# A change to a kernel

A Trainium2 kernel in raw Bass. Each change is traced through the code before it is run; then its result is given, and at the end why.

## The inputs

From the reference program:

~~~python
kernel_name = 'mk_xattn_ffn_d1_seqx_r8_d59c8d'
~~~

The reference program's inputs, by name, type and shape:

~~~text
x: float32 [64, 64, 256]
ctx_1024: float32 [64, 64, 128]
fside_BxSx2_0: float32 [64, 64, 2]
L0_xattn_Wq: float32 [256, 256]
L0_xattn_Wkv: float32 [128, 512]
L0_xattn_Wout: float32 [256, 256]
L0_xattn_bout: float32 [256]
L0_ffn_Wg: float32 [8, 256]
L0_ffn_W1: float32 [8, 176, 256]
L0_ffn_W2: float32 [8, 176, 256]
L0_ffn_W3: float32 [8, 256, 176]
~~~

## The kernel

This version passes the check below. Parts that the changes do not touch are left out, as marked.

~~~python
import math
from contextlib import ExitStack
import numpy as np
import concourse.bass as bass
from concourse import mybir
P = 128
ALU = mybir.AluOpType
ACT = mybir.ActivationFunctionType
F32 = mybir.dt.float32
FR = mybir.dt.float32r
BF16 = mybir.dt.bfloat16
I32 = mybir.dt.int32
U32 = mybir.dt.uint32
AX_X = mybir.AxisListType.X
MAGIC = 1.5 * 2.0 ** 23
EPS = 1e-5
class Turn:
    def __init__(self, i, c, u=2):
        self.i, self.c, self.u = i, c, u
    def plus(self, d):
        return Turn(self.i, self.c + d, self.u)
    def times(self, m, d=0):
        return self.i * (self.u * m) + (self.c * m + d)
# ... lines 24 to 26 left out
    def slot(self, ring):
        return self.c % ring
    def round(self, ring):
        return self.i * (self.u // ring) + self.c // ring
# ... lines 31 to 38 left out
    def within(self, end):
        return not isinstance(self.i, int) or 0 <= self.n < end
def xattn_ffn_kernel(nc, x, ctx_in, pos, Wq, Wkv, Wout, bout, Wg, W1, W2, W3, out):
    B, N, D = x.shape
    CD = ctx_in.shape[2]
    E, H, _ = W1.shape
    TOKENS = B * N
    T = TOKENS // P
    KC = D // P
    HEADS, HD = 32, 8
    RG = 4
    GH = 4
    GW = GH * HD
    TR = 4
    SCALE = float(np.float32(1.0) / np.sqrt(np.float32(HD)))
    HA = 96
    HB = H - HA
    OVER = HA - HB
# ... lines 57 to 62 stand in the diff
    x_rows = x.rearrange("b n d -> (b n) d")
    ctx_rows = ctx_in.rearrange("b n d -> (b n) d")
# ... lines 65 to 68 left out
    with ExitStack() as es:
        def sb(name, shape, dt=F32):
            return es.enter_context(nc.sbuf_tensor(name, shape, dt))
# ... lines 72 to 104 stand in the diff
        seen = sb("seen", [P, E], BF16)
# ... lines 106 to 112 stand in the diff
        mask32 = sb("mask32", [P, 32])
        mask = sb("mask", [P, GH])
        ones_pair = sb("ones_pair", [P, 2, 32])
        bout_sb = sb("bout_sb", [P, D])
# ... lines 117 to 119 left out
        cos_t = sb("cos_t", [P, T, 4])
        sin_t = sb("sin_t", [P, T, 2, 4])
        iota_e = sb("iota_e", [P, E])
        iota_ei = sb("iota_ei", [P, E], I32)
        region = sb("region", [P, E])
        dest_i = sb("dest_i", [P, T, 2], I32)
        dest = sb("dest", [P, T, 2])
# ... lines 127 to 138 stand in the diff
        w3_raw = sb("w3_raw", [P, KC, E, H])
        w3_hi = sb("w3_hi", [HA, E, 2, D], FR)
        cntf = sb("cntf", [1, E])
# ... lines 142 to 160 left out
        wdiff = sb("wdiff", [P, T])
# ... lines 162 to 164 left out
        with ExitStack() as attention:
            def early(name, shape):
                return attention.enter_context(nc.sbuf_tensor(name, shape, F32))
            late = early("late", [P, 6144])
            mid = early("mid", [P, 4096])
            xT = early("xT", [P, TR, 3 * P])
# ... lines 171 to 176 left out
        rope_b, rot = mid[:, 3072:3584], mid[:, 3584:4096]
# ... lines 178 to 186 left out
        w_in = sem("w_in")
# ... lines 188 to 195 left out
        rope_tables = sem("rope_tables")
        wt_done = sem("wt_done")
# ... lines 198 to 218 stand in the diff
        spare_in = sem("spare_in")
        cnt_done, cnt_i_done, tab_step, row_done, pad_in, pad2_in = (
            sem(s) for s in ("cnt_done", "cnt_i_done", "tab_step", "row_done", "pad_in", "pad2_in"))
# ... lines 222 to 228 left out
        wdiff_done, wexp_done, wtop_done = sem("wdiff_done"), sem("wexp_done"), sem("wtop_done")
        wg_done, wg_sb, w3_zero = sem("wg_done"), sem("wg_sb"), sem("w3_zero")
# ... lines 231 to 243 stand in the diff
        y_half = rope_a[:].rearrange("p (a d) -> p a d", a=2)
        def weight_bank(n):
# ... lines 246 to 259 left out
        def is_first(t, ahead):
            return isinstance(t.i, int) and t.c == -ahead
# ... lines 262 to 271 left out
        def wait_past(eng, semaphore, value):
            if not (isinstance(value, int) and value <= 0):
                eng.wait_ge(semaphore, value)
        def pipeline(body):
            def do(stage, t, *args):
                if t.within(T):
                    stage(t, *args)
            for c in range(-6, T + 4):
                body(do, Turn(0, c, TR))
        def blocks(eng, body, after, prepare=None):
            def do(stage, b):
                if b.within(NBLK):
                    stage(b)
# ... lines 285 to 311 left out
        def upto(value):
            return min(value, T) if isinstance(value, int) else value
# ... lines 314 to 316 left out
        def _(sp):
            def load_tile(t):
                wait_past(sp, xb_done, t.n - 1)
                wait_past(sp, xT_done, t.n - 1)
# ... lines 321 to 333 stand in the diff
                if c == 4:
                    sp.dma_start(w12b[:], W1[:, P:H, :].rearrange("e h d -> h e d")).then_inc(wf1_in, 16)
# ... lines 336 to 366 left out
            def load_block(b):
# ... lines 368 to 371 left out
                row = sp.value_load(row_i[0:1, bass.ds(b.n, 1)], min_val=0, max_val=E * RC + (SPARE - 1) * P)
# ... lines 373 to 390 left out
        def _(pool):
# ... lines 392 to 406 left out
            nc.gpsimd.iota(dest_i[:], [[P, T], [TOKENS, 2]], base=0, channel_multiplier=1).then_inc(pool_const, 1)
            nc.gpsimd.iota(iota_ei[:], [[1, E]], base=0, channel_multiplier=0).then_inc(pool_const, 1)
# ... lines 409 to 448 stand in the diff
                for c in range(KC):
                    nc.gpsimd.tensor_tensor(
                        km[:, c], kqT[:, t.par, KC + c].rearrange("p (b k) -> p b k", b=2).unsqueeze(2).broadcast_to(
                            [P, 2, GH, N]),
                        mask[:].unsqueeze(1).unsqueeze(3).broadcast_to([P, 2, GH, N]), ALU.mult).then_inc(km_done, 1)
            def scatter(t):
                pool.wait_ge(slot_done, t.n + 1)
                pool.wait_ge(x2c_done, t.n + 1)
                pool.wait_ge(rank_done, upto(t.n + 2))
                for k in range(2):
                    nc.gpsimd.indirect_dma_start(
                        routed[:, :], bass.IndirectOffsetOnAxis(ap=slots[:, t.slot(TR), k:k + 1], axis=0),
# ... lines 461 to 473 stand in the diff
                wait_past(pool, y_out[b.slot(RB)], b.round(RB) * 16)
# ... lines 475 to 493 left out
        def _(dve):
            V = nc.vector
            def stats_of_x(t):
                dve.wait_ge(in_tile[t.par], t.half * 32 + 32)
                wait_past(dve, mv1_done, t.n)
# ... lines 499 to 521 stand in the diff
                    V.tensor_reduce(negmax[:, t.par, 16 * half:16 * half + 16],
                                    ps_s[:, 1024 * half:1024 * half + 1024].rearrange("p (h k) -> p h k", k=N),
                                    AX_X, ALU.max, negate=True).then_inc(max_done, 1)
            def invert_sums(t):
                dve.wait_ge(pv_done, t.times(2, 2))
                wait_past(dve, norm_done, t.n)
                V.reciprocal(rden[:], ps_nd[:, D:2 * D]).then_inc(rden_done, 1)
            def normalise_attn(t):
                dve.wait_ge(rden_done, t.n + 1)
                wait_past(dve, out_done, t.n)
                V.tensor_tensor(attnT[:], ps_nd[:, 0:D], rden[:], ALU.mult).then_inc(norm_done, 1)
            def row(t):
                return xres[:, bass.ds(t.n, 1), :].rearrange("p a d -> p (a d)")
# ... lines 535 to 557 stand in the diff
                                idx8[:, 0:2].unsqueeze(2).broadcast_to([P, 2, E]), ALU.is_equal).then_inc(route_step, 1)
            def join_choices(t):
                dve.wait_ge(route_step, t.times(4, 3))
                wait_past(dve, rank_done, t.n)
                V.tensor_tensor(chosen[:], onehot[:, 0, :], onehot[:, 1, :], ALU.add).then_inc(top_done, 1)
# ... lines 563 to 569 stand in the diff
                V.tensor_tensor(place2[:], onehot[:], place[:].unsqueeze(1).broadcast_to([P, 2, E]), ALU.mult)\
                    .then_inc(route_step, 1)
            def set_slots(t):
                dve.wait_ge(route_step, t.times(4, 4))
                with nc.allow_low_precision(reason="sums of one row number and zeros"):
                    V.tensor_reduce(slots[:, t.slot(TR), :], place2[:], AX_X, ALU.add).then_inc(slot_done, 1)
            steps = [0]
            def step(ins):
                steps[0] += 1
                ins.then_inc(dve_step, 1)
                dve.wait_ge(dve_step, steps[0])
# ... lines 581 to 589 left out
            dve.wait_ge(pool_const, N_POOL_CONST)
            V.tensor_reduce(mask[:], mask32[:].rearrange("p (a h) -> p h a", h=GH), AX_X, ALU.add)\
                .then_inc(dve_const, 1)
            step(V.tensor_copy(iota_e[:], iota_ei[:]))
            V.tensor_scalar(region[:], iota_e[:], float(RC), None, ALU.mult).then_inc(dve_const, 1)
# ... lines 595 to 600 stand in the diff
                        for i in range(2):
                            ins = V.tensor_copy(
                                into.rearrange("p (c r i x m) -> p c r i x m", c=2, r=RG, i=2, m=4)[:, c, :, i]
                                .rearrange("p r (y z) m -> p r y z m", y=2),
                                raw.rearrange("p (r y c z m i) -> p r y c z m i", r=RG, y=2, c=2, z=2, i=2)[
# ... lines 606 to 612 stand in the diff
                    .then_inc(wqk_ready, 1)
# ... lines 614 to 625 left out
            def split_weights(which):
                for n in which:
                    if n == 0:
                        dve.wait_ge(pv_done, 2 * T)
                    dve.wait_ge(wt_hi, n + 1)
                    hi, lo, ps = weight_copy(n)
# ... lines 632 to 650 stand in the diff
                do(mean_of_x, t.plus(5))
                if is_first(t, 5):
# ... lines 653 to 656 left out
            dve.wait_ge(cnt_done, 1)
            tabs = [0]
            def tab(ins):
# ... lines 660 to 666 stand in the diff
            tab(V.tensor_scalar(nblk2[:], nblk[:], MAGIC, None, ALU.subtract))
            V.tensor_scalar(skip[:], nblk2[:], -float(P), float(RC), ALU.mult, ALU.add)
# ... lines 669 to 673 left out
            tab(V.tensor_reduce(blk_first[:], ended_n[:], AX_X, ALU.add))
            tab(V.scalar_tensor_tensor(blk_row[:], jrow[:], float(P), blk_first[:], ALU.mult, ALU.add))
# ... lines 676 to 682 stand in the diff
                V.tensor_tensor(gated[:, b.par, :], act_h[:, b.par, :], ps_h[b.par][:, H:2 * H], ALU.mult)\
# ... lines 684 to 728 left out
        def _(act):
            S = nc.scalar
            def copy_xT(t):
                act.wait_ge(xT_done, t.n + 1)
                wait_past(act, v_done, t.n - TR + 1)
                S.activation(xT[:, t.slot(TR)], ps_tr[:, 0:3 * P], ACT.Copy).then_inc(xT_sb, 1)
            def copy_v(t):
                act.wait_ge(v_done, t.n + 1)
                wait_past(act, pv_done, t.times(2, -2))
                for c in range(2):
# ... lines 739 to 745 stand in the diff
                act.wait_ge(kqT_done, t.n + 1)
                wait_past(act, st_done, t.times(2, -3))
                S.activation(kqT[:, t.par].rearrange("p x n -> p (x n)"), ps_tr[:], ACT.Copy).then_inc(kqT_sb, 1)
            def mask_queries(t):
                act.wait_ge(kqT_sb, t.n + 1)
                wait_past(act, st_done, t.times(2, -3))
                for h in range(GH):
                    ins = S.activation(qm[:, t.par, :, :, h, :],
                                       kqT[:, t.par, 0:KC].rearrange("p c (b k) -> p c b k", b=2), ACT.Copy,
                                       scale=mask[:, h:h + 1])
                ins.then_inc(qm_done, 1)
            def copy_mT(t):
                act.wait_ge(mT_done, t.n + 1)
                wait_past(act, ms_in, t.times(16 * RG, -16 * RG))
                S.activation(mT[:, t.par, :], ps_tr[0:HEADS, 0:P], ACT.Copy).then_inc(mT_sb, 1)
            def exponential(t, half):
                act.wait_ge(st_done, t.times(2, half + 1))
                wait_past(act, pv_done, t.times(2, half - 1))
# ... lines 764 to 782 stand in the diff
                for n in which:
                    act.wait_ge(wt_done, n + 1)
                    hi, _, ps = weight_copy(n)
                    S.activation(hi, ps, ACT.Copy).then_inc(wt_hi, 1)
            def sines():
                act.wait_ge(rope_tables, 1)
                af = ang[:].rearrange("p a t c h -> p a t (c h)")
                S.activation(sin_t[:, :, 0, :], af[:, 0], ACT.Sin, scale=-1.0).then_inc(rope_tables, 1)
                S.activation(sin_t[:, :, 1, :], af[:, 0], ACT.Sin).then_inc(rope_tables, 1)
# ... lines 792 to 803 stand in the diff
                weights(t, 0)
# ... lines 805 to 808 left out
                weights(t, 1)
# ... lines 810 to 816 stand in the diff
            pad_experts(act, E // 2, pad2_in)
# ... lines 818 to 846 left out
        def _(pe):
            M = nc.tensor
            def transpose_x(t):
                pe.wait_ge(xn_done, t.n + 1)
                pe.wait_ge(in_tile[t.par], t.half * 32 + 32)
                wait_past(pe, xT_sb, t.n)
                wait_past(pe, kqT_sb, t.n - 1)
# ... lines 854 to 874 stand in the diff
            def transpose_kq(t):
                pe.wait_ge(rot_done, t.n + 1)
                pe.wait_ge(xT_sb, upto(t.n + 2))
                wait_past(pe, mT_sb, t.n)
# ... lines 879 to 892 left out
            def transpose_max(t):
# ... lines 894 to 900 stand in the diff
                pe.wait_ge(max_done, upto2(t.times(2, 4)))
# ... lines 902 to 910 left out
                for r in range(RG):
                    row = slice(32 * r, 32 * r + 1)
# ... lines 913 to 917 left out
                        ins.then_inc(st_done, 1)
# ... lines 919 to 927 stand in the diff
                        for j in range(4):
# ... lines 929 to 932 left out
                for q in range(2):
                    for j in range(4):
                        r, y = 2 * c + j // 2, j % 2
                        ins = M.matmul(ps_nd[32 * j:32 * j + 32, D + c * P:D + (c + 1) * P], ones_pair[:, q, :],
                                       probs[:, r, :, 2 * y + q, :], start=(q == 0), stop=(q == 1))
# ... lines 938 to 969 stand in the diff
                for n in which:
                    kind, e, c = weight_bank(n)
                    if n == 0:
                        pe.wait_ge(exp_done, 2 * T)
# ... lines 974 to 986 left out
                    else:
                        M.transpose(ps[:, 0:P], w12a[:, e, c * P:(c + 1) * P], ident[:])
                        ins = M.transpose(ps[:, P:H], w12b[:, e, c * P:(c + 1) * P], ident[0:H - P, 0:H - P])
# ... lines 990 to 1026 stand in the diff
                for c in range(KC):
                    ins = M.transpose(ps_tr[:, c * P:(c + 1) * P], xb[:, b.slot(RB), c * P:(c + 1) * P], ident[:])
# ... lines 1029 to 1094 left out
~~~

## The check

Each version is built for the chip and then run in the instruction-level simulator with its race detector on. The run must end, and the outputs must be finite and agree with the reference within bounds. A version can fail by a data race, a semaphore race, a deadlock, NaN or inf, wrong values, a read of memory that it has not written, or a refusal by the build. The simulator fills memory that was never written with NaN and refuses most reads of bytes that still belong to an earlier tile. The race detector takes semaphore waits and drains, with what follows from them, as order. Queue order serves between TensorE's matmuls and transposes, except in the row-tile case below; on another engine it does not order a compute instruction's write after an earlier compute instruction's read, whatever the distance. It also counts as data races, when nothing orders them, two engines on one PSUM bank and 32-partition quadrant, reads included; two matmuls from different row tiles of one tiling mode into one bank and quadrant; and two Pool instructions in which different Q7 cores both read or both write the same 16 partitions, the cores being counted from each operand's start partition. A wait on an engine's compute instruction covers its earlier compute instructions. Most reads of SBUF or PSUM bytes last written under another tensor's name are refused, padding included.

## Change 1, to the kernel above

~~~diff
--- before.py
+++ after.py
@@ -57,6 +57,7 @@
     RC = TOKENS + P
     NBLK = 2 * TOKENS // P + E - 1
     SPARE = E - 1
+    NPAIR = T + 6
     RW = D + 1
     NOWHERE = 1 << 20
     assert N == 64 and P == 2 * N and T % 8 == 0 and CD == P and D == 2 * P
@@ -72,33 +73,37 @@
         def sem(name):
             return es.enter_context(nc.semaphore(name))
         ps_s = es.enter_context(nc.psum_tensor("logit_banks", [P, RG * 512], F32))
-        banks = [ps_s[:, n * 512:(n + 1) * 512] for n in range(RG)] + [
-            es.enter_context(nc.psum_tensor(f"bank{n}", [P, 512], F32)) for n in range(RG, 8)]
-        ps_qk, ps_vo, ps_nd, ps_tr = banks[4:8]
+        ps_qkv = es.enter_context(nc.psum_tensor("qkv_banks", [P, 1024], F32))
+        ps_nd = es.enter_context(nc.psum_tensor("bank6", [P, 512], F32))
+        ps_tr = es.enter_context(nc.psum_tensor("bank7", [P, 512], F32))
+        banks = [ps_s[:, n * 512:(n + 1) * 512] for n in range(RG)] + [ps_qkv[:, 0:512], ps_qkv[:, 512:1024],
+                                                                       ps_nd, ps_tr]
+        ps_q, ps_a, ps_rank = ps_qkv[:, 0:D], ps_qkv[:, D:D + E], ps_qkv[:, D + E:D + 2 * E]
+        ps_k, ps_v = ps_qkv[:, 512:768], ps_qkv[:, 768:1024]
         xres = sb("xres", [P, T, D])
         exp_i = sb("exp_i", [1, NBLK], I32)
         x_sb = sb("x_sb", [P, 2, D])
         ctx_sb = sb("ctx_sb", [P, 2, CD])
         xn = sb("xn", [P, 2, D])
         stats = sb("stats", [P, 2, 6])
-        mv1 = sb("mv1", [P, 2, 2])
-        rstd1 = sb("rstd1", [P, 2])
-        mv2 = sb("mv2", [P, 2, 2])
-        rstd2 = sb("rstd2", [P, 2])
-        var_eps1 = sb("var_eps1", [P, 1])
-        var_eps2 = sb("var_eps2", [P, 1])
-        minus_half = sb("minus_half", [P, 1])
+        mv = sb("mv", [P, NPAIR, 2, 2])
+        var_eps = sb("var_eps", [P, NPAIR, 2])
+        rstd = sb("rstd", [P, NPAIR, 2])
+        negmean = sb("negmean", [P, NPAIR, 2])
+        bias = sb("bias", [P, NPAIR, 2])
+        std1 = sb("std1", [P, NPAIR])
+        minus_half = sb("minus_half", [P, 2])
         rope_a = sb("rope_a", [P, 512])
         negmax = sb("negmax", [P, 2, HEADS])
         mT = sb("mT", [HEADS, 2, P])
-        negmean1 = sb("negmean1", [P, 2])
-        bias2 = sb("bias2", [P, 2])
         ones_row = sb("ones_row", [P, N])
         rden = sb("rden", [P, D])
         attnT = sb("attnT", [P, D])
         xs = sb("xs", [P, TR, 2, RW])
-        x2T = sb("x2T", [P, D])
-        top8 = sb("top8", [P, 8])
+        gate_x = sb("gate_x", [P, TR + 1, E])
+        gate_s = sb("gate_s", [P, E])
+        gate_b = sb("gate_b", [P, E])
+        top8 = sb("top8", [P, T, 8])
         idx8 = sb("idx8", [P, 8], U32)
         onehot = sb("onehot", [P, 2, E])
         chosen = sb("chosen", [P, E], BF16)
@@ -106,7 +111,6 @@
         place = sb("place", [P, E])
         place2 = sb("place2", [P, 2, E])
         slots = sb("slots", [P, TR, 2], I32)
-        topv = sb("topv", [P, T, 2])
         ident = sb("ident", [P, P])
         tri = sb("tri", [P, P], BF16)
         ones_bf = sb("ones_bf", [P, P], BF16)
@@ -127,12 +131,14 @@
         pad_row = sb("pad_row", [P, RW])
         wq_raw = sb("wq_raw", [P, KC, D])
         wkv_raw = sb("wkv_raw", [P, 2 * D])
-        wq_p = sb("wq_p", [P, KC, D])
+        wq_p = sb("wq_p", [P, KC, D + E])
         wk_p = sb("wk_p", [P, D])
         wv_p = sb("wv_p", [P, 2, P])
-        wout_sb = sb("wout_sb", [P, KC, D])
+        wout_sb = sb("wout_sb", [P, KC, D + E])
         wg_raw = sb("wg_raw", [E, D])
-        wgT = sb("wgT", [P, KC, E])
+        wg_sum = sb("wg_sum", [E, 1])
+        wg_mean = sb("wg_mean", [E, 1])
+        wg_c = sb("wg_c", [E, D])
         w12a = sb("w12a", [P, E, D])
         w12b = sb("w12b", [H - P, E, D])
         w12_hi = sb("w12_hi", [P, E, KC, 2 * H], FR)
@@ -198,21 +204,22 @@
         waits_over = sem("waits_over")
         wt_hi = sem("wt_hi")
         wt_sb = sem("wt_sb")
-        stats1_done, mv1_done, rstd1_done, xn_done, xb_done = (
-            sem(s) for s in ("stats1_done", "mv1_done", "rstd1_done", "xn_done", "xb_done"))
-        eps1_done, eps2_done = sem("eps1_done"), sem("eps2_done")
+        stats1_done, mv1_done, xn_done, xb_done = (sem(s) for s in ("stats1_done", "mv1_done", "xn_done", "xb_done"))
+        eps_done, rstd_done, negmean_done, bias_done, std_done = (
+            sem(s) for s in ("eps_done", "rstd_done", "negmean_done", "bias_done", "std_done"))
         xT_done, xT_sb, qk_done, v_done, v_sb = (sem(s) for s in ("xT_done", "xT_sb", "qk_done", "v_done", "v_sb"))
         rope_done, rot_done = sem("rope_done"), sem("rot_done")
         kqT_done, kqT_sb, km_done, qm_done = (sem(s) for s in ("kqT_done", "kqT_sb", "km_done", "qm_done"))
         s_done, max_done, mT_done, mT_sb, ms_in, st_done, exp_done, pv_done = (
             sem(s) for s in ("s_done", "max_done", "mT_done", "mT_sb", "ms_in", "st_done", "exp_done", "pv_done"))
-        negmean1_done, bias2_done = sem("negmean1_done"), sem("bias2_done")
+        gate_x_done, gate_done = sem("gate_x_done"), sem("gate_done")
+        wg_in, wg_centred, wout_T, wout_T_sb, bout_T, bout_T_sb, gate_w, gate_w_sb = (
+            sem(s) for s in ("wg_in", "wg_centred", "wout_T", "wout_T_sb", "bout_T", "bout_T_sb", "gate_w", "gate_w_sb"))
         rden_done, norm_done, out_done, x1_done = (sem(s) for s in ("rden_done", "norm_done", "out_done", "x1_done"))
-        stats2_done, mv2_done, rstd2_done, x2n_done = (
-            sem(s) for s in ("stats2_done", "mv2_done", "rstd2_done", "x2n_done"))
+        stats2_done, mv2_done = sem("stats2_done"), sem("mv2_done")
         x2c_done = sem("x2c_done")
-        x2T_done, x2T_sb, gate_done, top_done, rank_done, rank_read, slot_done = (
-            sem(s) for s in ("x2T_done", "x2T_sb", "gate_done", "top_done", "rank_done", "rank_read", "slot_done"))
+        top_done, rank_done, rank_read, slot_done = (
+            sem(s) for s in ("top_done", "rank_done", "rank_read", "slot_done"))
         route_step = sem("route_step")
         chosen_done = sem("chosen_done")
         scattered = [sem(f"scattered{n}") for n in range(TR)]
@@ -231,13 +238,14 @@
         y_back = [sem(f"y_back{n}") for n in range(4)]
         half_done, o_done = sem("half_done"), sem("o_done")
         o_stored = [sem(f"o_stored{n}") for n in range(4)]
-        N_POOL_CONST, N_DVE_CONST, N_W = 9, 9, 3
+        N_POOL_CONST, N_DVE_CONST, N_W = 9, 9, 2
         NWT = 2 * E * KC + E
         SLOT_BANKS = (0, 4, 4, 0, 4, 4, 0, 0, 4, 4, 0, 0)
         NWA = sum(SLOT_BANKS)
         NWB = NWT - 10
         wt_banks = [banks[0], banks[1], banks[2], banks[3]]
         ps_h, ps_y, ps_hT = banks[0:2], banks[2:4], banks[4:6]
+        woutT, boutT = late[:, 0:512], late[:, 512:768]
         y_sb = w12a[:, 0:RB, :]
         y_in = mid[:].rearrange("p (v k a d) -> p v k a d", v=4, k=2, a=2)
         o_sb = late[:, 0:2048].rearrange("p (v a d) -> p v a d", v=4, a=2)
@@ -321,13 +329,13 @@
                 sp.dma_start(x_sb[:, t.par, :], x_rows[bass.ds(t.times(P), P), :]).then_inc(in_tile[t.par], 16)
                 sp.dma_start(ctx_sb[:, t.par, :], ctx_rows[bass.ds(t.times(P), P), :]).then_inc(in_tile[t.par], 16)
             load_tile(Turn(0, 0, TR))
+            sp.dma_start(wg_raw[:], Wg).then_inc(wg_in, 16)
             sp.dma_start(wq_raw[:], Wq.rearrange("(c p) n -> p c n", p=P)).then_inc(wqk_in, 16)
             sp.dma_start(wkv_raw[:], Wkv).then_inc(wqk_in, 16)
             sp.dma_start(pos_sb[:], pos_rows).then_inc(pos_in, 16)
             load_tile(Turn(0, 1, TR))
             sp.dma_start(bout_sb[:], bout.rearrange("(a n) -> a n", a=1).broadcast_to([P, D])).then_inc(w_in, 16)
-            sp.dma_start(wout_sb[:], Wout.rearrange("(c p) n -> p c n", p=P)).then_inc(w_in, 16)
-            sp.dma_start(wg_raw[:], Wg).then_inc(w_in, 16)
+            sp.dma_start(wout_sb[:, :, 0:D], Wout.rearrange("(c p) n -> p c n", p=P)).then_inc(w_in, 16)
             def load_ffn(c):
                 if c == 2:
                     sp.dma_start(w12a[:], W1[:, 0:P, :].rearrange("e h d -> h e d")).then_inc(wf1_in, 16)
@@ -409,40 +417,37 @@
             nc.gpsimd.iota(jrow_i[:], [[1, NBLK]], base=0, channel_multiplier=0).then_inc(pool_const, 1)
             nc.gpsimd.memset(pad_row[:, D:RW], float(NOWHERE)).then_inc(pool_const, 1)
             nc.gpsimd.memset(onesrow[:], 1.0).then_inc(pool_const, 1)
-            def rstd_of_x(t):
-                pool.wait_ge(mv1_done, t.n + 1)
-                wait_past(pool, rstd1_done, t.n)
-                nc.gpsimd.tensor_scalar(var_eps1[:], mv1[:, t.par, 1:2], EPS, None, ALU.add).then_inc(eps1_done, 1)
-                pool.wait_ge(eps1_done, t.n + 1)
-                wait_past(pool, xn_done, t.n - 1)
-                nc.gpsimd.tensor_tensor(rstd1[:, t.par:t.par + 1], var_eps1[:], minus_half[:], ALU.pow)\
-                    .then_inc(rstd1_done, 1)
-                nc.gpsimd.tensor_scalar(negmean1[:, t.par:t.par + 1], mv1[:, t.par, 0:1], -1.0, None, ALU.mult)\
-                    .then_inc(negmean1_done, 1)
-            def rstd_of_x1(t):
-                pool.wait_ge(mv2_done, t.n + 1)
-                wait_past(pool, rstd2_done, t.n)
-                nc.gpsimd.tensor_scalar(var_eps2[:], mv2[:, t.par, 1:2], EPS, None, ALU.add).then_inc(eps2_done, 1)
-                pool.wait_ge(eps2_done, t.n + 1)
-                wait_past(pool, x2c_done, t.n - 1)
-                nc.gpsimd.tensor_tensor(rstd2[:, t.par:t.par + 1], var_eps2[:], minus_half[:], ALU.pow)\
-                    .then_inc(rstd2_done, 1)
-                pool.wait_ge(rstd2_done, t.n + 1)
-                nc.gpsimd.tensor_scalar(bias2[:, t.par:t.par + 1], mv2[:, t.par, 0:1], rstd2[:, t.par:t.par + 1],
-                                        -1.0, ALU.mult, ALU.mult).then_inc(bias2_done, 1)
+            def pair(t):
+                j = t.c + 4
+                kinds = slice(0 if t.plus(4).within(T) else 1, 2 if t.plus(-2).within(T) else 1)
+                if kinds.start == 0:
+                    pool.wait_ge(mv1_done, t.n + 5)
+                if kinds.stop == 2:
+                    pool.wait_ge(mv2_done, t.n - 1)
+                nc.gpsimd.tensor_scalar(var_eps[:, j, kinds], mv[:, j, kinds, 1], EPS, None, ALU.add)\
+                    .then_inc(eps_done, 1)
+                nc.gpsimd.tensor_scalar(negmean[:, j, kinds], mv[:, j, kinds, 0], -1.0, None, ALU.mult)\
+                    .then_inc(negmean_done, 1)
+                pool.wait_ge(eps_done, j + 1)
+                nc.gpsimd.tensor_tensor(rstd[:, j, kinds], var_eps[:, j, kinds], minus_half[:, kinds], ALU.pow)\
+                    .then_inc(rstd_done, 1)
+                pool.wait_ge(rstd_done, j + 1)
+                if kinds.start == 0:
+                    nc.gpsimd.tensor_tensor(std1[:, j:j + 1], var_eps[:, j, 0:1], rstd[:, j, 0:1], ALU.mult)\
+                        .then_inc(std_done, 1)
+                if kinds.stop == 2:
+                    pool.wait_ge(negmean_done, j + 1)
+                    nc.gpsimd.tensor_tensor(bias[:, j, 1:2], negmean[:, j, 1:2], rstd[:, j, 1:2], ALU.mult)\
+                        .then_inc(bias_done, 1)
             def normalise_x(t):
-                pool.wait_ge(negmean1_done, t.n + 1)
+                pool.wait_ge(negmean_done, t.n + 1)
                 wait_past(pool, xT_done, t.n - 1)
-                nc.gpsimd.tensor_scalar(xn[:, t.par, :], x_sb[:, t.par, :], negmean1[:, t.par:t.par + 1],
-                                        rstd1[:, t.par:t.par + 1], ALU.add, ALU.mult).then_inc(xn_done, 1)
+                nc.gpsimd.tensor_scalar(xn[:, t.par, :], x_sb[:, t.par, :], negmean[:, t.n, 0:1],
+                                        rstd[:, t.n, 0:1], ALU.add, ALU.mult).then_inc(xn_done, 1)
             def add_bias(t):
                 pool.wait_ge(w_in, 16 * N_W)
                 nc.gpsimd.tensor_tensor(xres[:, bass.ds(t.n, 1), :].rearrange("p a d -> p (a d)"),
                                         x_sb[:, t.par, :], bout_sb[:], ALU.add).then_inc(xb_done, 1)
-            def rotate(t):
-                pool.wait_ge(rope_done, t.n + 1)
-                wait_past(pool, kqT_done, t.n)
-                nc.gpsimd.tensor_tensor(rot[:], rope_a[:], rope_b[:], ALU.add).then_inc(rot_done, 1)
             def mask_keys(t):
                 pool.wait_ge(kqT_sb, t.n + 1)
                 wait_past(pool, s_done, t.n)
@@ -461,13 +466,12 @@
                         xs[:, t.slot(TR), k, :], None).then_inc(scattered[t.slot(TR)], 16)
             pool.wait_ge(dve_const, N_DVE_CONST)
             def body(do, t):
-                do(rstd_of_x1, t.plus(-2))
-                do(rstd_of_x, t.plus(4))
+                if t.plus(4).within(T) or t.plus(-2).within(T):
+                    pair(t)
                 do(normalise_x, t.plus(4))
                 do(add_bias, t.plus(4))
-                do(scatter, t.plus(-4))
+                do(scatter, t.plus(-3))
                 do(mask_keys, t.plus(2))
-                do(rotate, t.plus(3))
             pipeline(body)
             def take_dest(b):
                 pool.wait_ge(blk_in[b.slot(RB)], b.round(RB) * 16 + 16)
@@ -499,23 +503,35 @@
                 V.bn_stats(stats[:, 0, :], x_sb[:, t.par, :]).then_inc(stats1_done, 1)
             def mean_of_x(t):
                 dve.wait_ge(stats1_done, t.n + 1)
-                wait_past(dve, xn_done, t.n - 1)
-                V.bn_aggr(mv1[:, t.par, :], stats[:, 0, :]).then_inc(mv1_done, 1)
+                V.bn_aggr(mv[:, t.n, 0, :], stats[:, 0, :]).then_inc(mv1_done, 1)
             def rope(t):
                 dve.wait_ge(qk_done, t.n + 1)
                 if is_first(t, 0):
                     dve.wait_ge(rope_tables, 4)
                 wait_past(dve, rot_done, t.n)
-                cos = cos_t[:, bass.ds(t.n, 1), :].rearrange("p a c -> p (a c)")
-                V.tensor_tensor(rope_a[:].rearrange("p (s c) -> p s c", c=4),
-                                ps_qk[:].rearrange("p (s c) -> p s c", c=4),
-                                cos.unsqueeze(1).broadcast_to([P, P, 4]), ALU.mult)
+                cos = cos_t[:, t.n, :]
+                qk = ps_qkv[:].rearrange("p (x f) -> p x f", x=2)[:, :, 0:D]
+                V.tensor_tensor(rope_a[:].rearrange("p (x s c) -> p x s c", x=2, c=4),
+                                qk.rearrange("p x (s c) -> p x s c", c=4),
+                                cos.unsqueeze(1).unsqueeze(1).broadcast_to([P, 2, D // 4, 4]), ALU.mult)
                 for i in range(2):
-                    sn = sin_t[:, bass.ds(t.n, 1), i, :].rearrange("p a c -> p (a c)")
-                    o = rope_b.rearrange("p (s i h c) -> p s i h c", s=4 * RG, i=2, c=4)[:, :, i]
-                    q = ps_qk[:].rearrange("p (s i h c) -> p s i h c", s=4 * RG, i=2, c=4)[:, :, 1 - i]
-                    ins = V.tensor_tensor(o, q, sn.unsqueeze(1).unsqueeze(1).broadcast_to([P, 4 * RG, GH, 4]), ALU.mult)
+                    sn = sin_t[:, t.n, i, :]
+                    o = rope_b.rearrange("p (x s i h c) -> p x s i h c", x=2, s=2 * RG, i=2, c=4)[:, :, :, i]
+                    q = qk.rearrange("p x (s i h c) -> p x s i h c", s=2 * RG, i=2, c=4)[:, :, :, 1 - i]
+                    for x in range(2):
+                        ins = V.tensor_tensor(
+                            o[:, x], q[:, x],
+                            sn.unsqueeze(1).unsqueeze(1).broadcast_to([P, 2 * RG, GH, 4]), ALU.mult)
                 ins.then_inc(rope_done, 1)
+            def keep_gate(t):
+                dve.wait_ge(std_done, t.n + 1)
+                dve.wait_ge(gate_w_sb, 2)
+                V.scalar_tensor_tensor(gate_x[:, t.slot(TR + 1), :], ps_a, std1[:, t.n:t.n + 1], gate_b[:],
+                                       ALU.mult, ALU.add).then_inc(gate_x_done, 1)
+            def rotate(t):
+                dve.wait_ge(rope_done, t.n + 1)
+                wait_past(dve, kqT_done, t.n)
+                V.tensor_tensor(rot[:], rope_a[:], rope_b[:], ALU.add).then_inc(rot_done, 1)
             def peak(t):
                 dve.wait_ge(s_done, t.n + 1)
                 for half in range(2):
@@ -535,23 +551,25 @@
             def residual(t):
                 dve.wait_ge(out_done, t.n + 1)
                 dve.wait_ge(xb_done, t.n + 1)
-                V.tensor_tensor(row(t), ps_vo[:, 0:D], row(t), ALU.add).then_inc(x1_done, 1)
+                V.tensor_tensor(row(t), ps_nd[:, 0:D], row(t), ALU.add).then_inc(x1_done, 1)
+            def scores(t):
+                dve.wait_ge(gate_x_done, t.n + 1)
+                V.tensor_tensor(gate_s[:], ps_nd[:, D:D + E], gate_x[:, t.slot(TR + 1), :], ALU.add)\
+                    .then_inc(gate_done, 1)
             def stats_of_x1(t):
                 dve.wait_ge(x1_done, t.n + 1)
                 wait_past(dve, mv2_done, t.n)
                 V.bn_stats(stats[:, 1, :], row(t)).then_inc(stats2_done, 1)
             def mean_of_x1(t):
                 dve.wait_ge(stats2_done, t.n + 1)
-                wait_past(dve, bias2_done, t.n - 1)
-                V.bn_aggr(mv2[:, t.par, :], stats[:, 1, :]).then_inc(mv2_done, 1)
+                V.bn_aggr(mv[:, t.n + 6, 1, :], stats[:, 1, :]).then_inc(mv2_done, 1)
             def best_scores(t):
                 dve.wait_ge(gate_done, t.n + 1)
                 wait_past(dve, slot_done, t.n)
-                V.max(top8[:], ps_qk[:, 0:E]).then_inc(route_step, 1)
+                V.max(top8[:, t.n, :], gate_s[:]).then_inc(route_step, 1)
             def best_experts(t):
                 dve.wait_ge(route_step, t.times(4, 1))
-                V.max_index(idx8[:], top8[:], ps_qk[:, 0:E]).then_inc(route_step, 1)
-                V.tensor_copy(topv[:, bass.ds(t.n, 1), :].rearrange("p a k -> p (a k)"), top8[:, 0:2])
+                V.max_index(idx8[:], top8[:, t.n, :], gate_s[:]).then_inc(route_step, 1)
             def mark_choices(t):
                 dve.wait_ge(route_step, t.times(4, 2))
                 V.tensor_tensor(onehot[:], iota_e[:].unsqueeze(1).broadcast_to([P, 2, E]),
@@ -563,7 +581,7 @@
             def place_tokens(t):
                 dve.wait_ge(rank_done, t.n + 1)
                 wait_past(dve, chosen_done, t.n)
-                V.tensor_tensor(place[:], ps_qk[:, E:2 * E], region[:], ALU.add).then_inc(rank_read, 1)
+                V.tensor_tensor(place[:], ps_rank, region[:], ALU.add).then_inc(rank_read, 1)
                 V.tensor_tensor(seen[:], seen[:], chosen[:], ALU.add).then_inc(chosen_done, 1)
             def select_places(t):
                 dve.wait_ge(rank_read, t.n + 1)
@@ -595,6 +613,10 @@
             V.tensor_copy(jrow[:], jrow_i[:]).then_inc(dve_const, 1)
             V.tensor_copy(dest[:], dest_i[:]).then_inc(dve_const, 1)
             def prepare():
+                dve.wait_ge(wg_in, 16)
+                step(V.tensor_reduce(wg_sum[:], wg_raw[:], AX_X, ALU.add))
+                step(V.tensor_scalar(wg_mean[:], wg_sum[:], -1.0 / D, None, ALU.mult))
+                V.tensor_scalar(wg_c[:], wg_raw[:], wg_mean[:, 0:1], None, ALU.add).then_inc(wg_centred, 1)
                 dve.wait_ge(wqk_in, 32)
                 def by_head(into, raw):
                     for c in range(2):
@@ -606,7 +628,7 @@
                                     :, :, :, c, :, :, i])
                     ins.then_inc(wqk_ready, 1)
                 for c in range(KC):
-                    by_head(wq_p[:, c], wq_raw[:, c])
+                    by_head(wq_p[:, c, 0:D], wq_raw[:, c])
                 by_head(wk_p[:], wkv_raw[:, 0:D])
                 V.tensor_copy(wv_p[:].rearrange("p c (y x) -> p y c x", x=2 * HD),
                               wkv_raw[:, D:2 * D].rearrange("p (y c x) -> p y c x", c=2, x=2 * HD))\
@@ -632,19 +654,22 @@
                     V.tensor_tensor(lo, ps, hi.bitcast(F32), ALU.subtract).then_inc(wt_sb, 1)
             def body(do, t):
                 do(peak, t.plus(1))
-                do(best_scores, t.plus(-3))
-                do(best_experts, t.plus(-3))
-                do(mark_choices, t.plus(-3))
-                do(join_choices, t.plus(-3))
+                do(best_scores, t.plus(-2))
+                do(best_experts, t.plus(-2))
+                do(mark_choices, t.plus(-2))
+                do(join_choices, t.plus(-2))
                 weights(t, 0)
                 do(invert_sums, t.plus(-1))
                 do(normalise_attn, t.plus(-1))
-                do(place_tokens, t.plus(-3))
-                do(select_places, t.plus(-3))
+                do(place_tokens, t.plus(-2))
+                do(select_places, t.plus(-2))
                 weights(t, 1)
-                do(set_slots, t.plus(-3))
+                do(set_slots, t.plus(-2))
                 do(rope, t.plus(3))
+                do(keep_gate, t.plus(3))
+                do(rotate, t.plus(3))
                 do(residual, t.plus(-1))
+                do(scores, t.plus(-1))
                 do(stats_of_x1, t.plus(-1))
                 do(stats_of_x, t.plus(5))
                 do(mean_of_x1, t.plus(-1))
@@ -660,7 +685,7 @@
                 tabs[0] += 1
                 ins.then_inc(tab_step, 1)
                 dve.wait_ge(tab_step, tabs[0])
-            tab(V.tensor_copy(cntf[:], ps_vo[0:1, 0:E]))
+            tab(V.tensor_copy(cntf[:], ps_k[0:1, 0:E]))
             V.tensor_copy(cnt_i[:], cntf[:]).then_inc(cnt_i_done, 1)
             tab(V.tensor_scalar(nblk[:], cntf[:], 1.0 / P, (P - 1) / P - 0.5 + 0.5 / P, ALU.mult, ALU.add))
             tab(V.tensor_scalar(nblk[:], nblk[:], MAGIC, None, ALU.add))
@@ -676,7 +701,8 @@
             V.tensor_copy(row_i[:], blk_row[:]).then_inc(row_done, 1)
             tab(V.tensor_reduce(blk_exp[:], ended[:], AX_X, ALU.add))
             tab(V.tensor_scalar(exp_i[:], blk_exp[:], float(E - 1), None, ALU.min))
-            V.tensor_tensor(wdiff[:], topv[:, :, 1], topv[:, :, 0], ALU.subtract).then_inc(wdiff_done, 1)
+            tab(V.tensor_tensor(wdiff[:], top8[:, :, 1], top8[:, :, 0], ALU.subtract))
+            V.tensor_tensor(wdiff[:], wdiff[:], rstd[:, 6:6 + T, 1], ALU.mult).then_inc(wdiff_done, 1)
             def gate(b):
                 dve.wait_ge(silu_done, b.n + 1)
                 wait_past(dve, hT_done, b.n - 1)
@@ -739,7 +765,7 @@
                     into = vst[64 * c:64 * c + 64, t.par].rearrange("p (j q) c -> p j q c", q=2)
                     for q in range(2):
                         ins = S.activation(into[:, :, q, 16 * c + 8 * q:16 * c + 8 * q + 8],
-                                           ps_vo[64 * c:64 * c + 64, D:2 * D].rearrange(
+                                           ps_v[64 * c:64 * c + 64, :].rearrange(
                                                "p (j q d) -> p j q d", q=2, d=HD)[:, :, q], ACT.Copy)
                 ins.then_inc(v_sb, 1)
             def copy_kqT(t):
@@ -764,19 +790,15 @@
                 S.activation(pT[:, 1024 * half:1024 * half + 1024], ps_s[:, 1024 * half:1024 * half + 1024], ACT.Exp,
                              scale=SCALE).then_inc(exp_done, 1)
             def normalise_x1(t):
-                act.wait_ge(bias2_done, t.n + 1)
+                act.wait_ge(bias_done, t.n + 1)
                 wait_past(act, scattered[t.slot(TR)], t.round(TR) * 32)
                 row = xres[:, bass.ds(t.n, 1), :].rearrange("p a d -> p (a d)")
                 for k in range(2):
-                    S.activation(xs[:, t.slot(TR), k, 0:D], row, ACT.Identity, bias=bias2[:, t.par:t.par + 1],
-                                 scale=rstd2[:, t.par:t.par + 1]).then_inc(x2n_done, 1)
+                    S.activation(xs[:, t.slot(TR), k, 0:D], row, ACT.Identity, bias=bias[:, t.n + 6, 1:2],
+                                 scale=rstd[:, t.n + 6, 1:2])
                 S.activation(xs[:, t.slot(TR), :, D:RW],
                              dest[:, bass.ds(t.n, 1), :].rearrange("p a k -> p (a k)").unsqueeze(2), ACT.Copy)\
                     .then_inc(x2c_done, 1)
-            def copy_x2T(t):
-                act.wait_ge(x2T_done, t.n + 1)
-                wait_past(act, gate_done, t.n)
-                S.activation(x2T[:], ps_tr[:, 0:D], ACT.Copy).then_inc(x2T_sb, 1)
             def weights(t, slot):
                 copy_weights(banks_of(t, slot))
             def copy_weights(which):
@@ -792,12 +814,23 @@
                 S.activation(cos_t[:], af[:, 1], ACT.Sin).then_inc(rope_tables, 1)
             def copy_wg():
                 act.wait_ge(wg_done, 1)
-                S.activation(wgT[:], ps_nd[:, 0:KC * E].rearrange("p (c e) -> p c e", c=KC), ACT.Copy)\
+                S.activation(wq_p[:, :, D:D + E], ps_nd[:, 0:KC * E].rearrange("p (c e) -> p c e", c=KC), ACT.Copy)\
                     .then_inc(wg_sb, 1)
+            def copy_gate_weights():
+                act.wait_ge(wout_T, 1)
+                S.activation(woutT, ps_nd[:], ACT.Copy).then_inc(wout_T_sb, 1)
+                act.wait_ge(bout_T, 1)
+                S.activation(boutT, ps_nd[:, 0:D], ACT.Copy).then_inc(bout_T_sb, 1)
+                act.wait_ge(gate_w, 1)
+                S.activation(wout_sb[:, :, D:D + E], ps_nd[:, D:D + 2 * E].rearrange("p (c e) -> p c e", c=KC), ACT.Copy)\
+                    .then_inc(gate_w_sb, 1)
+                S.activation(gate_b[:], ps_nd[:, D + 2 * E:D + 3 * E], ACT.Copy).then_inc(gate_w_sb, 1)
             act.wait_ge(dve_const, N_DVE_CONST)
             def body(do, t):
-                if is_first(t, 0):
+                if is_first(t, 4):
                     copy_wg()
+                if is_first(t, 3):
+                    copy_gate_weights()
                 do(mask_queries, t.plus(1))
                 do(normalise_x1, t.plus(-2))
                 do(copy_mT, t.plus(1))
@@ -810,7 +843,6 @@
                 do(copy_xT, t.plus(4))
                 if is_first(t, 4):
                     sines()
-                do(copy_x2T, t.plus(-2))
                 weights(t, 2)
                 weights(t, 3)
             pipeline(body)
@@ -854,21 +886,27 @@
                 for c in range(KC):
                     M.transpose(ps_tr[:, c * P:(c + 1) * P], xn[:, t.par, c * P:(c + 1) * P], ident[:])
                 M.transpose(ps_tr[:, D:D + P], ctx_sb[:, t.par, :], ident[:]).then_inc(xT_done, 1)
-            def project_qk(t):
+            def project_k(t):
                 pe.wait_ge(xT_sb, t.n + 1)
                 wait_past(pe, rope_done, t.n)
-                wait_past(pe, rank_read, t.n - 5)
+                wait_past(pe, v_sb, t.n - 2)
+                M.matmul(ps_k, xT[:, t.slot(TR), D:D + P], wk_p[:], start=True, stop=True)
+            def project_q(t):
+                pe.wait_ge(xT_sb, t.n + 1)
+                wait_past(pe, rope_done, t.n)
+                wait_past(pe, gate_x_done, t.n)
+                wait_past(pe, rank_read, t.n - 4)
                 for c in range(KC):
-                    M.matmul(ps_qk[:, 0:D], xT[:, t.slot(TR), c * P:(c + 1) * P], wq_p[:, c, :],
-                             start=(c == 0), stop=(c == KC - 1))
-                M.matmul(ps_qk[:, D:2 * D], xT[:, t.slot(TR), D:D + P], wk_p[:], start=True, stop=True)\
-                    .then_inc(qk_done, 1)
+                    ins = M.matmul(ps_qkv[:, 0:D + E], xT[:, t.slot(TR), c * P:(c + 1) * P], wq_p[:, c, :],
+                                   start=(c == 0), stop=(c == KC - 1))
+                ins.then_inc(qk_done, 1)
             def project_v(t):
+                pe.wait_ge(xT_sb, t.n + 1)
                 wait_past(pe, v_sb, t.n)
-                wait_past(pe, x1_done, t.n - 2)
+                pe.wait_ge(rope_done, upto(t.n + 2))
                 for b in range(2):
                     for c in range(2):
-                        ins = M.matmul(ps_vo[64 * c:64 * c + 64, D + b * P:D + (b + 1) * P],
+                        ins = M.matmul(ps_v[64 * c:64 * c + 64, b * P:(b + 1) * P],
                                        xT[:, t.slot(TR), D + 64 * b:D + 64 * b + 64], wv_p[:, c, :],
                                        start=True, stop=True)
                 ins.then_inc(v_done, 1)
@@ -894,7 +932,6 @@
                 pe.wait_ge(max_done, t.times(2, 2))
                 pe.wait_ge(xT_sb, upto(t.n + 3))
                 pe.wait_ge(kqT_sb, t.n + 1)
-                wait_past(pe, x2T_sb, t.n - 3)
                 M.transpose(ps_tr[0:HEADS, 0:P], negmax[:, t.par, :], ident[:]).then_inc(mT_done, 1)
             def shifted_logits(t):
                 pe.wait_ge(qm_done, t.n + 1)
@@ -919,9 +956,10 @@
             def attend(t, c):
                 pe.wait_ge(exp_done, t.times(2, c + 1))
                 if c == 0:
-                    pe.wait_ge(wg_sb, 1)
                     pe.wait_ge(v_sb, t.n + 1)
-                    wait_past(pe, norm_done, t.n)
+                    pe.wait_ge(gate_w_sb, 2)
+                    wait_past(pe, x1_done, t.n)
+                    wait_past(pe, gate_done, t.n)
                 probs = pT.rearrange("p (r b h k) -> p r b h k", r=RG, b=2, k=N)
                 for b in range(2):
                     for q in range(2):
@@ -938,32 +976,17 @@
                 ins.then_inc(pv_done, 1)
             def project_out(t):
                 pe.wait_ge(norm_done, t.n + 1)
-                pe.wait_ge(v_sb, upto(t.n + 3))
                 for c in range(KC):
-                    ins = M.matmul(ps_vo[:, 0:D], attnT[:, c * P:(c + 1) * P], wout_sb[:, c, :],
+                    ins = M.matmul(ps_nd[:, 0:D + E], attnT[:, c * P:(c + 1) * P], wout_sb[:, c, :],
                                    start=(c == 0), stop=(c == KC - 1))
                 ins.then_inc(out_done, 1)
-            def transpose_x1(t):
-                pe.wait_ge(x2n_done, t.times(2, 1))
-                pe.wait_ge(mT_sb, upto(t.n + 4))
-                pe.wait_ge(kqT_sb, upto(t.n + 5))
-                pe.wait_ge(xT_sb, upto(t.n + 7))
-                for c in range(KC):
-                    ins = M.transpose(ps_tr[:, c * P:(c + 1) * P], xs[:, t.slot(TR), 0, c * P:(c + 1) * P], ident[:])
-                ins.then_inc(x2T_done, 1)
-            def score(t):
-                pe.wait_ge(x2T_sb, t.n + 1)
-                pe.wait_ge(rope_done, upto(t.n + 6))
-                wait_past(pe, rank_read, t.n)
-                for c in range(KC):
-                    ins = M.matmul(ps_qk[:, 0:E], x2T[:, c * P:(c + 1) * P], wgT[:, c, :],
-                                   start=(c == 0), stop=(c == KC - 1))
-                ins.then_inc(gate_done, 1)
             def rank(t):
                 pe.wait_ge(top_done, t.n + 1)
                 wait_past(pe, chosen_done, t.n)
-                M.matmul(ps_qk[:, E:2 * E], tri[:], chosen[:], start=True, stop=False)
-                M.matmul(ps_qk[:, E:2 * E], ones_bf[:], seen[:], start=False, stop=True).then_inc(rank_done, 1)
+                pe.wait_ge(rope_done, upto(t.n + 5))
+                pe.wait_ge(gate_x_done, upto(t.n + 5))
+                M.matmul(ps_rank, tri[:], chosen[:], start=True, stop=False)
+                M.matmul(ps_rank, ones_bf[:], seen[:], start=False, stop=True).then_inc(rank_done, 1)
             def weights(t, slot):
                 transpose_weights(banks_of(t, slot))
             def transpose_weights(which):
@@ -990,37 +1013,59 @@
                     ins.then_inc(wt_done, 1)
             pe.wait_ge(pool_const, N_POOL_CONST)
             def transpose_wg():
+                pe.wait_ge(wg_centred, 1)
+                for c in range(KC):
+                    ins = M.transpose(ps_nd[:, c * E:(c + 1) * E], wg_c[:, c * P:(c + 1) * P], ident[0:E, 0:E])
+                ins.then_inc(wg_done, 1)
+            def make_gate_weights():
+                pe.wait_ge(wg_sb, 1)
                 pe.wait_ge(w_in, 16 * N_W)
-                for c in range(KC):
-                    ins = M.transpose(ps_nd[:, c * E:(c + 1) * E], wg_raw[:, c * P:(c + 1) * P], ident[0:E, 0:E])
-                ins.then_inc(wg_done, 1)
+                for d in range(KC):
+                    for f in range(KC):
+                        ins = M.transpose(ps_nd[:, d * D + f * P:d * D + (f + 1) * P], wout_sb[:, f, d * P:(d + 1) * P],
+                                          ident[:])
+                ins.then_inc(wout_T, 1)
+                pe.wait_ge(wout_T_sb, 1)
+                for d in range(KC):
+                    ins = M.transpose(ps_nd[:, d * P:(d + 1) * P], bout_sb[:, d * P:(d + 1) * P], ident[:])
+                ins.then_inc(bout_T, 1)
+                pe.wait_ge(bout_T_sb, 1)
+                for f in range(KC):
+                    for d in range(KC):
+                        M.matmul(ps_nd[:, D + f * E:D + (f + 1) * E], woutT[:, d * D + f * P:d * D + (f + 1) * P],
+                                 wq_p[:, d, D:D + E], start=(d == 0), stop=(d == KC - 1))
+                for d in range(KC):
+                    ins = M.matmul(ps_nd[:, D + 2 * E:D + 3 * E], boutT[:, d * P:(d + 1) * P], wq_p[:, d, D:D + E],
+                                   start=(d == 0), stop=(d == KC - 1))
+                ins.then_inc(gate_w, 1)
             pe.wait_ge(dve_const, N_DVE_CONST)
             def body(do, t):
+                if is_first(t, 4):
+                    transpose_wg()
                 if is_first(t, 3):
                     pe.wait_ge(wqk_ready, KC + 2)
-                if is_first(t, 0):
-                    transpose_wg()
                 do(logits, t.plus(1))
-                do(score, t.plus(-3))
                 do(attend, t.plus(-1), 0)
                 do(attend, t.plus(-1), 1)
                 weights(t, 0)
                 do(transpose_max, t.plus(1))
                 do(shifted_logits, t)
-                do(rank, t.plus(-3))
+                do(rank, t.plus(-2))
                 weights(t, 1)
                 do(transpose_kq, t.plus(2))
+                do(project_k, t.plus(3))
                 do(project_v, t.plus(1))
-                do(project_qk, t.plus(3))
+                do(project_q, t.plus(3))
+                if is_first(t, 3):
+                    make_gate_weights()
                 do(project_out, t.plus(-1))
                 weights(t, 2)
                 do(transpose_x, t.plus(4))
-                do(transpose_x1, t.plus(-2))
                 weights(t, 3)
             pipeline(body)
             pe.wait_ge(chosen_done, T)
             pe.wait_ge(x1_done, T)
-            M.matmul(ps_vo[:, 0:E], ones_bf[:], seen[:], start=True, stop=True).then_inc(cnt_done, 1)
+            M.matmul(ps_k[:, 0:E], ones_bf[:], seen[:], start=True, stop=True).then_inc(cnt_done, 1)
             def transpose_block(b):
                 pe.wait_ge(blk_in[b.slot(RB)], b.round(RB) * 16 + 16)
                 wait_past(pe, bT_sb, b.n)
~~~

### Trace

1. The diff in order.
- NPAIR = T+6.
- PSUM: `qkv_banks` spans banks 4 and 5. Bank 4 holds ps_q 0:256, ps_a and ps_rank; bank 5 holds ps_k 512:768 and ps_v 768:1024. ps_nd is bank 6, ps_tr bank 7.
- SBUF: per-tile mv, var_eps, rstd, negmean, bias and std1; gate_x, gate_s and gate_b; top8 per tile; wq_p and wout_sb widened by E; wg_sum, wg_mean, wg_c. x2T, wgT and topv go.
- Semaphores: eps, rstd, negmean, bias, std, gate_x and the gate-weight chain. N_W is 2. woutT and boutT lie in `late`.
- SP: Wg is loaded early on wg_in.
- Pool: `pair` replaces both rstd stages, scatter moves to t-3, rotate leaves.
- DVE: rope reads both halves of qkv; keep_gate, rotate and scores are new; routing moves to t-2.
- ACT: copy_v reads ps_v; copy_x2T goes; copy_gate_weights is new.
- PE: project_qk splits into project_k and project_q; project_v has new waits; project_out is D+E wide and goes to bank 6; transpose_x1 and score go; make_gate_weights is new; the count matmul goes to ps_k.

2. Do the counts in `pair` agree? It runs for c = -4..T+1, with j = c+4 = 0..T+5, which fits NPAIR. At c=-4 kinds is 0:1, mv1_done is awaited at 1 and eps_done at 1. At c=2 (T≥8) j=6, kinds is 0:2, and mv2_done ≥ 1 covers tile 0, written at mv[:, 0+6, 1]. At c=T+1 kinds is 1:2 and mv2_done ≥ T. eps, rstd and negmean rise once per call. bias_done rises once per x1 tile, and normalise_x1 waits for n+1. The counts close. normalise_x reads rstd after Pool itself has waited for rstd_done ≥ j+1.

3. Is the E-wide part of wq_p written before project_q(0)? ACT writes it in copy_wg at the head of turn -4. project_q(0) waits for xT_sb ≥ 1, which copy_xT(0) raises later on the same ACT queue, and a wait covers earlier instructions. PE transpose_wg opens turn -4 behind wg_centred, so nothing circles.

4. Does the gate-weight chain hang? DVE stops in keep_gate(0), turn -3, for gate_w_sb ≥ 2. PE in turn -3 runs project_q(0), then make_gate_weights; these need xT_sb, wg_sb, w_in ≥ 32 and ACT's copies at the head of its turn -3. None needs keep_gate(0). w_in receives bout and Wout, 32. The steps alternate on bank 6: wout_T, wout_T_sb, bout_T, bout_T_sb, gate_w. attend waits for gate_w_sb ≥ 2 before it reuses the bank. No hang appears here. Whether the columns of `late` are free then depends partly on lines left out.

5. Operands. keep_gate has one PSUM tensor (ps_a) plus SBUF gate_b; residual and scores each have one PSUM input. project_q writes 256+E columns from the start of bank 4, under 512. The rope split by x leaves [P, 8, 4, 4]. All are legal.

6. Bank 4. project_q(c+3) waits for rope_done and gate_x_done ≥ c+3 and rank_read ≥ c-1, which covers place_tokens(c-2). rank(c-2) waits for rope_done and gate_x_done ≥ c+3, so the readers of tile c+2 are over. In the attention pipeline only PE and DVE touch this bank, and both directions are ordered.

7. Bank 5 now has three users: PE (project_k, project_v), DVE (rope, through `qk = ps_qkv[:]...[:, :, 0:D]`, whose x=1 half is columns 512:768) and ACT (copy_v, on ps_v). Before the change rope read bank 4 alone.
- project_k(c+3) waits for v_sb ≥ c+1, so copy_v(c) is over.
- project_v(c+1) waits for `rope_done, upto(t.n + 2)` = c+3, so rope(c+2) is over before v(c+1) is written.
- Question: what orders copy_v(c+1), an ACT read, against rope(c+3), a DVE read?

8. Trace turn c=-1. PE issues project_k(2), project_v(0) (rope_done ≥ 2) and project_q(2). When project_v(0) completes, v_done = 1 and copy_v(0) may read bank 5. project_q(2) waits for xT_sb ≥ 3, rope_done ≥ 2 and gate_x_done ≥ 2; its rank_read value is negative. None is v_sb. It raises qk_done to 3, and rope(2) starts on `dve.wait_ge(qk_done, t.n + 1)` and rot_done ≥ 2. rot_done is now raised by DVE itself. Neither wait carries copy_v(0).

9. Could another path carry it? In PE turn -1 the xT_sb waits reach 3, raised by copy_xT(2) in ACT turn -2. copy_v(0) cannot stand before that: project_k(2) needs xT_sb ≥ 3 and precedes project_v(0) on PE, so the pair would lock. In DVE turn -1, peak(0) takes s_done, a PE event earlier than project_v(0). A weights slot can wait for wt_hi, but the slots of this turn are empty.

10. Could rope(2) be ordered first instead? The place of copy_v in ACT's body is left out, but the removed line in project_out, `pe.wait_ge(v_sb, upto(t.n + 3))`, asked for copy_v(c+1) within turn c, ahead of transpose_x(c+4) and hence of copy_xT(c+4). No hunk moves it, so copy_v(c+1) stands before copy_xT(c+4) in ACT's turn c. A stage that needs rope(c+3) is transpose_kq(c+3), in PE turn c+1. Nothing ACT awaits by then implies rope(c+3). So the order is missing both ways.

11. Middle turn c=3: project_v(4), project_q(6); copy_v(4) and rope(6) run in parallel. PE's v_sb waits so far are ≥ 3 (attend(2)) and ≥ 4 (project_k(6) and project_v(4)), covering copy_v only up to copy_v(3). The last such turn is c=T-4, with rope(T-1) beside copy_v(T-3). The columns differ (512:768 against 768:1024), but the PSUM rules of the Trainium skill say ScalarE and VectorE reads in one bank and quadrant collide even at disjoint columns. rope covers all 128 partitions and copy_v covers 0:64 and 64:128, so all four quadrants meet.

12. Remaining places. Bank 6: project_out(c-1) waits for norm_done, after both DVE reads of ps_nd; attend(t) waits for x1_done and gate_done. Bank 7 loses transpose_x1 along with its waits. The final count in ps_k comes after x1_done ≥ T; with attend's v_sb waits behind it, ACT is out of bank 5. No other fault shows.

13. Weighing. Nothing found blocks the build or stops the run. The unordered pair in bank 5 exists on every schedule from turn -1 on, and the check counts two engines' reads of one bank and quadrant as a data race. The forecast is a PSUM bank conflict between rope and copy_v. The remaining doubt is the unseen placement of copy_v, bounded by the removed v_sb wait.

Verdict before the run: it fails with a data race (chance of passing: 8 in 100).

### Result

The version failed with a data race.

~~~text
PsumBankConflict: PSUM bank conflict (core 0): DVE READ(qkv_banks) and the earlier Activation READ(qkv_banks) both use PSUM bank 5, partitions 0-31, and nothing orders them: the earlier instruction is Activation instruction #20 and engine DVE is only synchronized with Activation instructions through #17.
Prior Instruction I-4629 : ACT Activation out=[dt.float32@late_set+2088:[[6144, 64], [64, 16], [1, 8]]] in=[dt.float32@qkv_banks_set+776:[[1024, 64], [16, 16], [1, 8]], 0, 1, 0] func=ActivationFunctionType.Copy 
Current Instruction I-2294 : DVE TensorTensor wait:S[rot_done]>=2 out=[dt.float32@rope_a_set:[[512, 128], [1, 512]]] in=[dt.float32@qkv_banks_set:[[1024, 128], [512, 2], [1, 256]], dt.float32@cos_t_set+8:[[128, 128], [0, 2], [0, 64], [1, 4]]] op=AluOpType.mult 
~~~

## Trying a fix

Steps 7 to 11 found it: Activation #20 is copy_v(0) at column 776, the DVE read rope(2), both bank 5. rope must await `v_sb`. The same slip elsewhere: set_slots lost its order after scatter(t-4) with `copy_x2T`; `wdiff` reads Pool's last `rstd` without a wait.

~~~diff
--- before.py
+++ after.py
@@ -510,4 +510,5 @@
                     dve.wait_ge(rope_tables, 4)
                 wait_past(dve, rot_done, t.n)
+                wait_past(dve, v_sb, t.n - 1)
                 cos = cos_t[:, t.n, :]
                 qk = ps_qkv[:].rearrange("p (x f) -> p x f", x=2)[:, :, 0:D]
@@ -590,4 +591,5 @@
             def set_slots(t):
                 dve.wait_ge(route_step, t.times(4, 4))
+                wait_past(dve, scattered[t.slot(TR)], t.round(TR) * 32)
                 with nc.allow_low_precision(reason="sums of one row number and zeros"):
                     V.tensor_reduce(slots[:, t.slot(TR), :], place2[:], AX_X, ALU.add).then_inc(slot_done, 1)
@@ -703,4 +705,5 @@
             tab(V.tensor_scalar(exp_i[:], blk_exp[:], float(E - 1), None, ALU.min))
             tab(V.tensor_tensor(wdiff[:], top8[:, :, 1], top8[:, :, 0], ALU.subtract))
+            dve.wait_ge(rstd_done, NPAIR)
             V.tensor_tensor(wdiff[:], wdiff[:], rstd[:, 6:6 + T, 1], ALU.mult).then_inc(wdiff_done, 1)
             def gate(b):
~~~

rope(c+3) now follows copy_v(c+1), and project_v already puts rope(c+2) before it. copy_v needs nothing from rope(c+3), so no circle appears. scatter(t-4) is issued three turns before set_slots(t), and scatter(t) follows slot_done. `pair` raises rstd_done T+6 times, which is NPAIR. The main risks are the left-out order of ACT's body and another dependency lost with the removed stages. Chance of passing: 77 in 100.

The patched version passed the check.

The pass confirms the repair as a whole, not each hunk, and it was not run on a chip. It cures the bank 5 fault and gives up the overlap of `rope(t)` with `copy_v(t-2)`. "rope must await `v_sb`" is too strong: a wait in `project_q` would reach rope through `qk_done`. "without a wait" for `wdiff` guesses at left-out lines; `rstd_done, NPAIR` may add order already there.

## Why change 1 failed

The deciding rule is the check's: two engines on one PSUM bank and quadrant need an order, reads included. Before the change, separate banks kept these lines apart: `rope` read `ps_qk` in bank 4, `copy_v` read `ps_vo` in bank 5. The Trainium skill's PSUM page gives error 1004 and mostly wrong data for such reads. A chip is exposed whenever the two overlap (not run).

The trace in hindsight. Steps 7 to 9 decided it, and step 8 named the very pair.

Step 12, "No other fault shows", is likely false: `set_slots` writes `slots[:, t.slot(TR), :]` while the scatter of tile t-4 may still read it. Before, `score` used x2T, made from `xs` after `normalise_x1` had waited for `scattered`, so routing inherited that wait. The removed `transpose_x1`, `copy_x2T` and `score` carried it; `gate_done` now comes from `scores` without it. The failing run did not report this, and no run tested it alone. The patched version has the `scattered` wait.

Step 10 rested on the left-out place of `copy_v` and on a removed wait. The message confirms the missing order from ACT to DVE.

To carry over. When a change makes a stage read or write another PSUM bank, list every other engine's accesses to the same bank and quadrants, reads included, and find what orders each pair, one way or the other. When a block is removed, follow the waits that later stages inherited through it, such as a buffer-reuse wait on a DMA.
